# A change to a kernel

A Trainium2 kernel in Tile for eight cores. Each change is traced through the code before it is run; then its result is given, and at the end why.

## The inputs

From the reference program:

~~~python
kernel_name = 'mk_decoder_postln_d1_seqx_r8_0d24fe'
~~~

The reference program's inputs, by name, type and shape, before any split over the cores:

~~~text
x: bfloat16 [16, 100, 128]
ctx_1024: bfloat16 [16, 1444, 128]
L0_attn_Wh: bfloat16 [128, 128]
L0_attn_bh: bfloat16 [128]
L0_attn_Wq: bfloat16 [128, 128]
L0_attn_bq: bfloat16 [128]
L0_attn_Wk: bfloat16 [128, 128]
L0_attn_bk: bfloat16 [128]
L0_attn_Wv: bfloat16 [128, 128]
L0_attn_bv: bfloat16 [128]
L0_attn_beta: bfloat16 [128]
L0_attn_ln_w: bfloat16 [128]
L0_attn_ln_b: bfloat16 [128]
L0_attn_Wo: bfloat16 [128, 128]
L0_attn_bo: bfloat16 [128]
L0_xattn_qln_g: bfloat16 [128]
L0_xattn_qln_b: bfloat16 [128]
L0_xattn_kvln_g: bfloat16 [128]
L0_xattn_kvln_b: bfloat16 [128]
L0_xattn_Wq: bfloat16 [128, 128]
L0_xattn_Wk: bfloat16 [128, 128]
L0_xattn_Wv: bfloat16 [128, 128]
L0_xattn_Wg: bfloat16 [128, 128]
L0_xattn_bg: bfloat16 [128]
L0_xattn_Wo: bfloat16 [128, 128]
L0_ffn_Wr: bfloat16 [128, 8]
L0_ffn_Wg: bfloat16 [8, 128, 512]
L0_ffn_Wu: bfloat16 [8, 128, 512]
L0_ffn_Wd: bfloat16 [8, 512, 128]
~~~

## The kernel

This version passes the check below.

~~~python
import math
import numpy as np
import ml_dtypes
import concourse.tile as tile
from concourse import bass, mybir
N_CORES = 8
NB = 2
NQ = 100
C = 128
NH = 16
KEYS = 1444
NT = 11
REM = KEYS - NT * 128
NE = 8
HID = 512
EPS = 1e-5
HALF = 8 * NQ
DEPTH_SCALE = 1.0 / math.sqrt(12)
F32 = mybir.dt.float32
BF16 = mybir.dt.bfloat16
ALU = mybir.AluOpType
ACT = mybir.ActivationFunctionType
C_ID = 0
C_M144 = 128
C_HM = C_M144 + 144
C_END = C_HM + 4
def _consts():
    a = np.zeros((128, C_END), np.float32)
    a[:, C_ID:C_ID + 128] = np.eye(128)
    j = np.arange(128)
    a[:, C_M144:C_M144 + 128] = (j[:, None] % NH) == (j[None, :] % NH)
    a[:, C_M144 + 128:C_M144 + 144] = (j[:, None] % NH) == np.arange(NH)[None, :]
    for i in range(4):
        a[:, C_HM + i] = ((j % 32) // 8) == i
    return a.astype(ml_dtypes.bfloat16)
def input_shard_spec():
    ax = ("core_a", "core_b", "hbm")
    return {"x": (ax, None, None), "ctx_1024": (ax, None, None)}
def kernel(tc, ins, outs):
    nc = tc.nc
    x, ctx, out = ins["x"], ins["ctx_1024"], outs[0]
    V, S, G, T = nc.vector, nc.scalar, nc.gpsimd, nc.tensor
    consts_d = nc.inline_tensor(_consts())
    from contextlib import ExitStack
    with ExitStack() as es:
        cp = es.enter_context(tc.sbuf_pool(name="cp", bufs=1))
        wk = es.enter_context(tc.sbuf_pool(name="wk", bufs=2))
        pp = es.enter_context(tc.sbuf_pool(name="pp", bufs=4))
        ps = es.enter_context(tc.psum_pool(name="ps", bufs=2))
        def row(name):
            return ins[name][:].unsqueeze(0)
        def col(name):
            return ins[name][:].unsqueeze(1)
        xs = cp.tile([NQ, NB, C], BF16, name="xs")
        nc.sync.dma_start(out=xs[:], in_=x[:, :, :].rearrange("b n c -> n b c"))
        cst = cp.tile([128, C_END], BF16, name="cst")
        S.dma_start(out=cst[:], in_=consts_d[:])
        ident = cst[:, C_ID:C_ID + 128]
        m144 = cst[:, C_M144:C_M144 + 144]
        hmask = cst[:, C_HM:C_HM + 4]
        brow = cp.tile([1, 7, 128], BF16, name="brow")
        BK, BQ, BV, BH, BETA, BO, BG = range(7)
        for i, nm in ((BK, "attn_bk"), (BV, "attn_bv"), (BQ, "attn_bq"), (BH, "attn_bh"), (BETA, "attn_beta")):
            G.dma_start(out=brow[:, i, :], in_=row("L0_" + nm))
        wkvh = cp.tile([128, 3, 128], BF16, name="wkvh")
        wq = cp.tile([128, 128], BF16, name="wq")
        xw = cp.tile([128, 5, 128], BF16, name="xw")
        XQ, XK, XV, XG, XO = range(5)
        cx = cp.tile([128, 23, C], BF16, name="cx")
        wo = cp.tile([128, 128], BF16, name="wo")
        lnw_b = cp.tile([NQ, 128], BF16, name="lnw_b")
        lnb_b = cp.tile([NQ, 128], BF16, name="lnb_b")
        lncol = cp.tile([128, 4], BF16, name="lncol")
        def load_ctx(b, t0, n, eng):
            s0 = 12 * b + t0
            eng.dma_start(out=cx[:, s0:s0 + n, :],
                          in_=ctx[b, 128 * t0:128 * (t0 + n), :].rearrange("(p t) d -> p t d", t=n))
        V.memset(cx[:, 11, :], 0.0)
        nc.sync.dma_start(out=wkvh[:, 0, :], in_=ins["L0_attn_Wk"][:, :])
        nc.sync.dma_start(out=wq[:], in_=ins["L0_attn_Wq"][:, :])
        nc.sync.dma_start(out=wkvh[:, 1, :], in_=ins["L0_attn_Wv"][:, :])
        load_ctx(0, 0, 4, nc.sync)
        nc.sync.dma_start(out=wkvh[:, 2, :], in_=ins["L0_attn_Wh"][:, :])
        nc.sync.dma_start(out=xw[:, XK, :], in_=ins["L0_xattn_Wk"][:, :])
        nc.sync.dma_start(out=xw[:, XQ, :], in_=ins["L0_xattn_Wq"][:, :])
        nc.sync.dma_start(out=lnw_b[:], in_=ins["L0_attn_ln_w"][:].partition_broadcast(NQ))
        nc.sync.dma_start(out=lnb_b[:], in_=ins["L0_attn_ln_b"][:].partition_broadcast(NQ))
        nc.sync.dma_start(out=xw[:, XV, :], in_=ins["L0_xattn_Wv"][:, :])
        for i, nm in enumerate(["kvln_g", "kvln_b", "qln_g", "qln_b"]):
            G.dma_start(out=lncol[:, i:i + 1], in_=col("L0_xattn_" + nm))
        G.dma_start(out=brow[:, BO, :], in_=row("L0_attn_bo"))
        G.dma_start(out=brow[:, BG, :], in_=row("L0_xattn_bg"))
        nc.sync.dma_start(out=wo[:], in_=ins["L0_attn_Wo"][:, :])
        load_ctx(0, 4, 7, nc.sync)
        nc.sync.dma_start(out=xw[:, XG, :], in_=ins["L0_xattn_Wg"][:, :])
        nc.sync.dma_start(out=xw[:, XO, :], in_=ins["L0_xattn_Wo"][:, :])
        nc.sync.dma_start(out=cx[0:REM, 11, :], in_=ctx[0, 128 * NT:KEYS, :])
        nc.sync.dma_start(out=cx[64:64 + REM, 11, :], in_=ctx[1, 128 * NT:KEYS, :])
        load_ctx(1, 0, 11, nc.sync)
        wr = cp.tile([128, NE], BF16, name="wr")
        nc.sync.dma_start(out=wr[:], in_=ins["L0_ffn_Wr"][:, :])
        wg = cp.tile([128, NE, HID], BF16, name="wg")
        wu = cp.tile([128, NE, HID], BF16, name="wu")
        wd = cp.tile([128, NE, HID], BF16, name="wd")
        for h in range(2):
            e = slice(4 * h, 4 * h + 4)
            nc.sync.dma_start(out=wg[:, e, :], in_=ins["L0_ffn_Wg"][e].rearrange("e c h -> c e h"))
            nc.sync.dma_start(out=wu[:, e, :], in_=ins["L0_ffn_Wu"][e].rearrange("e c h -> c e h"))
            nc.sync.dma_start(out=wd[:, e, :].rearrange("p e (t c) -> p e t c", t=4),
                              in_=ins["L0_ffn_Wd"][e].rearrange("e (p t) c -> p e t c", t=4))
        ones = cp.tile([1, 2 * NQ], BF16, name="ones")
        V.memset(ones[:], 1.0)
        vo = cp.tile([NQ, NB, 144], BF16, name="vo")
        V.memset(vo[:, :, 128:144], 1.0)
        tw = cp.tile([1, 4], F32, name="tw")
        S.activation(tw[:, 0:1], ones[:, 0:1], ACT.Sigmoid)
        vext = cp.tile([128, 24, NH, 9], BF16, name="vext")
        V.memset(vext[:, 0:11, :, 8], 1.0)
        V.memset(vext[:, 12:23, :, 8], 1.0)
        for s_, k0 in ((11, 0), (23, 64)):
            G.memset(vext[:, s_, :, :], 0.0)
            G.memset(vext[k0:k0 + REM, s_, :, 8], 1.0)
        xhT = cp.tile([128, 23, 128], BF16, name="xhT")
        neghalf = cp.tile([128, 4], F32, name="neghalf")
        V.memset(neghalf[:], -0.5)
        epsc = cp.tile([128, 2], F32, name="epsc")
        V.memset(epsc[:, 0:1], EPS)
        V.memset(epsc[:, 1:2], EPS * EPS / (1.0 + EPS))
        Pb = [cp.tile([128, HALF + 28], BF16, name="P%d" % i) for i in range(4)]
        for i in range(4):
            G.memset(Pb[i][:, HALF:HALF + 28], 0.0)
        def psm(nm="mm", shape=(128, 512), dt=F32):
            return ps.tile(list(shape), dt, name=nm, tag="mm", bufs=2)
        def psp(nm="pp", shape=(128, 512), dt=F32):
            return ps.tile(list(shape), dt, name=nm, tag="pp", bufs=1)
        def pss():
            return ps.tile([128, 2, 512], F32, name="ss", tag="ss")
        def bn(src, nm):
            st = wk.tile([NQ, 6], F32, name="st" + nm)
            mv = wk.tile([NQ, 2], F32, name="mv" + nm)
            V.bn_stats(st[:], src)
            V.bn_aggr(mv[:], st[:])
            return mv
        def rsqrt(dst, var, eps):
            p, n = var.shape[0], var.shape[1]
            ve = wk.tile([128, 4], F32, name="ve")
            G.tensor_scalar_add(ve[0:p, 0:n], var, eps)
            G.tensor_tensor(out=dst, in0=ve[0:p, 0:n], in1=neghalf[0:p, 0:n], op=ALU.pow)
        xT = cp.tile([128, NB, NQ], BF16, name="xT")
        ks = cp.tile([NQ, NB, 128], BF16, name="ks")
        qT = cp.tile([128, NB, NQ], BF16, name="qT")
        hw = cp.tile([NQ, NB, 128], F32, name="hw")
        hb = cp.tile([NQ, NB, 128], F32, name="hb")
        hmf = cp.tile([128, 4], F32, name="hmf")
        wkm = cp.tile([128, 4, 128], BF16, name="wkm")
        A = cp.tile([128, 4, 512], BF16, name="A")
        wT = cp.tile([128, 3, 128], BF16, name="wT")
        lnf = cp.tile([128, 4], F32, name="lnf")
        Us = [[cp.tile([128, 400], BF16, name="U%d%d" % (b, g)) for g in range(4)] for b in range(NB)]
        x1s = [cp.tile([NQ, 128], F32, name="x1_%d" % b) for b in range(NB)]
        gates = [cp.tile([NQ, 128], F32, name="gate%d" % b) for b in range(NB)]
        x2s = [cp.tile([NQ, 128], F32, name="x2_%d" % b) for b in range(NB)]
        x2bs = [cp.tile([NQ, 128], BF16, name="x2b_%d" % b) for b in range(NB)]
        x2Ts = [cp.tile([128, NQ], BF16, name="x2T_%d" % b) for b in range(NB)]
        xcs = [cp.tile([128, NE, NQ], BF16, name="xc_%d" % b) for b in range(NB)]
        D = {}
        def phase_a(b):
            xb = xs[:, b, :]
            p2 = psm()
            T.matmul(p2[:, 0:144], lhsT=ks[:, b, :], rhs=vo[:, b, :], start=True, stop=True)
            M = wk.tile([128, 144], BF16, name="M")
            V.tensor_mul(M[:], p2[:, 0:144], m144)
            yield "kv"
            p3 = psm()
            T.matmul(p3[0:NQ, 0:144], lhsT=qT[:, b, :], rhs=M[:], start=True, stop=True)
            yield "num"
            r = wk.tile([NQ, 16], F32, name="rden")
            V.reciprocal(r[:], p3[0:NQ, 128:144])
            at = wk.tile([NQ, 128], F32, name="at")
            V.tensor_mul(at[:].rearrange("p (m h) -> p m h", h=NH),
                         p3[0:NQ, 0:128].rearrange("p (m h) -> p m h", h=NH),
                         r[:].unsqueeze(1).to_broadcast([NQ, 8, NH]))
            mv = bn(at[:], "a")
            rs = wk.tile([NQ, 1], F32, name="rsa")
            rsqrt(rs[:], mv[:, 1:2], EPS)
            yield "stat"
            V.scalar_tensor_tensor(at[:], in0=at[:], scalar=mv[:, 0:1], in1=hw[:, b, :],
                                   op0=ALU.subtract, op1=ALU.mult)
            yield "stt"
            if b:
                weights_c([1, 2])
                yield
            gt = wk.tile([NQ, 128], BF16, name="gt")
            V.scalar_tensor_tensor(gt[:], in0=at[:], scalar=rs[:], in1=hb[:, b, :], op0=ALU.mult, op1=ALU.add)
            yield "gt"
            if b:
                pb = phase_b(0)
                pull(pb)
                yield
                pull(pb, 5)
                yield
                yield
            p4 = psm()
            T.matmul(p4[0:NQ, 0:128], lhsT=ones[:, 0:NQ], rhs=brow[:, BO, :], start=True, stop=False)
            pg = psm("gTp", (128, NQ), BF16)
            T.transpose(pg[:], gt[:], ident[0:NQ, 0:NQ])
            yield "T"
            gT = wk.tile([128, NQ], BF16, name="gT")
            V.tensor_copy(gT[:], pg[:])
            yield "gT"
            if b:
                yield
            T.matmul(p4[0:NQ, 0:128], lhsT=gT[:], rhs=wo[:], start=False, stop=True)
            yield "wo"
            y = wk.tile([NQ, 128], F32, name="ya")
            V.scalar_tensor_tensor(y[:], in0=p4[0:NQ, 0:128], scalar=0.0, in1=xb, op0=ALU.max, op1=ALU.add)
            mv = bn(y[:], "b")
            r2 = wk.tile([NQ, 2], F32, name="r2")
            rsqrt(r2[:, 0:1], mv[:, 1:2], EPS * EPS / (1.0 + EPS))
            rsqrt(r2[:, 1:2], mv[:, 1:2], EPS)
            yield "stat2"
            if b:
                yield
                yield
            z = wk.tile([NQ, 128], BF16, name="z")
            V.tensor_scalar(z[:], y[:], mv[:, 0:1], r2[:, 0:1], op0=ALU.subtract, op1=ALU.mult)
            yield "z"
            if b:
                yield
            pz = psm("zTp", (128, NQ), BF16)
            T.transpose(pz[:], z[:], ident[0:NQ, 0:NQ])
            yield "zT"
            qn = wk.tile([128, NQ], BF16, name="qn")
            V.tensor_scalar(qn[:], pz[:], lnf[:, 2:3], lnf[:, 3:4], op0=ALU.mult, op1=ALU.add)
            D["a", b] = (y, mv, r2, qn)
            yield "qn"
        def make_u(b):
            qn = D["a", b][3]
            ups = []
            for g in range(4):
                up = psm()[:] if g < 2 or b else u2[:, g % 2, :]
                for i in range(4):
                    T.matmul(up[:, NQ * i:NQ * i + NQ], lhsT=A[:, g, 128 * i:128 * i + 128], rhs=qn[:],
                             start=True, stop=True)
                if b == 0 and g % 2 == 0:
                    u2 = pss()
                    S.copy(out=Us[b][g][:], in_=up[:, 0:400])
                else:
                    V.tensor_copy(Us[b][g][:], up[:, 0:400])
                yield
        def phase_b(b):
            y, mv, r2, qn = D["a", b]
            V.tensor_scalar(x1s[b][:], y[:], mv[:, 0:1], r2[:, 1:2], op0=ALU.subtract, op1=ALU.mult)
            p6 = psm()
            T.matmul(p6[0:NQ, 0:128], lhsT=ones[:, 0:NQ], rhs=brow[:, BG, :], start=True, stop=False)
            T.matmul(p6[0:NQ, 0:128], lhsT=qn[:], rhs=wT[:, 1, :], start=False, stop=True)
            yield
            yield
            S.activation(gates[b][:], p6[0:NQ, 0:128], ACT.Tanh, scale=0.5)
            G.tensor_scalar(gates[b][:], gates[b][:], 1.0, 0.5, op0=ALU.add, op1=ALU.mult)
            yield
        groups = {0: (0, 2), 6: (2, 2), 1: (4, 4), 2: (8, 4), 3: (12, 4), 4: (16, 4), 5: (20, 3)}
        def pbn(gi, t):
            t0, n = groups[gi]
            if t == 0:
                D["p", gi] = (wk.tile([128, 4, 6], F32, name="cst6"), wk.tile([128, 4, 2], F32, name="cmv", bufs=3),
                              wk.tile([128, 4], F32, name="crs", bufs=3))
            if t < n:
                V.bn_stats(D["p", gi][0][:, t, :], cx[:, t0 + t, :])
        def paggr(gi):
            t0, n = groups[gi]
            st, mv, rs = D["p", gi]
            for t in range(n):
                V.bn_aggr(mv[:, t, :], st[:, t, :])
            rsqrt(rs[:, 0:n], mv[:, 0:n, 1], EPS)
        def pnorm(gi, half):
            t0, n = groups[gi]
            st, mv, rs = D["p", gi]
            if half == 0:
                D["xh", gi] = wk.tile([128, 4, 128], BF16, name="xh")
            xh = D["xh", gi]
            for t in range(2 * half, min(n, 2 * half + 2)):
                eng = V if gi in (0, 6) else G
                eng.tensor_scalar(xh[:, t, :], cx[:, t0 + t, :], mv[:, t, 0:1], rs[:, t:t + 1],
                                  op0=ALU.subtract, op1=ALU.mult)
        def ptrans(gi):
            t0, n = groups[gi]
            pt = psp("xhTp", (128, 4, 128), BF16)
            for t in range(n):
                T.transpose(pt[:, t, :], D["xh", gi][:, t, :], ident)
                if t == n - 1:
                    V.tensor_scalar(xhT[:, t0:t0 + n, :], pt[:, 0:n, :], lnf[:, 0:1], lnf[:, 1:2],
                                    op0=ALU.mult, op1=ALU.add)
                    if gi == 2:
                        V.memset(xhT[:, 11, REM:64], 0.0)
                        V.memset(xhT[:, 11, 64 + REM:128], 0.0)
                yield
        def vproj(gi):
            t0, n = groups[gi]
            pv = psp()
            for t in range(n):
                T.matmul(pv[:, 128 * t:128 * t + 128], lhsT=xhT[:, t0 + t, :], rhs=wT[:, 0, :], start=True, stop=True)
                if t < n - 1:
                    yield
            m = 3 if gi == 2 else n
            V.tensor_copy(vext[:, t0:t0 + m, :, 0:8],
                          pv[:, 0:128 * m].rearrange("p (t h e) -> p t h e", h=NH, e=8))
            if gi == 2:
                for s_, k0 in ((11, 0), (23, 64)):
                    V.tensor_copy(vext[k0:k0 + REM, s_, :, 0:8],
                                  pv[k0:k0 + REM, 384:512].rearrange("p (h e) -> p h e", e=8))
            yield
        SC = 1.0 / math.sqrt(8.0)
        def score(k, slot, half, parts):
            P = Pb[k % 4]
            sp = pss()
            for g2 in range(2):
                for (b, k0, kn) in parts:
                    T.matmul(sp[k0:k0 + kn, g2, 0:400], lhsT=xhT[:, slot, k0:k0 + kn],
                             rhs=Us[b][2 * half + g2][:], start=True, stop=True, tile_position=(0, k0))
            S.activation(P[:, 0:HALF].rearrange("p (g c) -> p g c", g=2), sp[:, :, 0:400], ACT.Exp, scale=SC)
        def apply(k, slot, half, parts):
            P = Pb[k % 4]
            for (b, k0, kn) in parts:
                vs = 23 if k0 else slot
                for h in range(8):
                    hh = 8 * half + h
                    T.matmul(acc[:, b, 9 * hh:9 * hh + 9], lhsT=P[:, NQ * h:NQ * h + 128],
                             rhs=vext[:, vs, hh, :], start=(k == 0 and h == 0),
                             stop=(slot == (11 if b == 0 else 22)), skip_group_check=True)
        def layernorm(y, dsts):
            mv = bn(y, "c")
            rs = wk.tile([NQ, 1], F32, name="rsc")
            rsqrt(rs[:], mv[:, 1:2], EPS)
            yield 2
            for d in dsts:
                V.tensor_scalar(d, y, mv[:, 0:1], rs[:], op0=ALU.subtract, op1=ALU.mult)
        def post_attn(b):
            t9 = acc[0:NQ, b, :].rearrange("q (h e) -> q h e", e=9)
            r = wk.tile([NQ, NH], F32, name="rx")
            V.reciprocal(r[:], t9[:, :, 8])
            yg = wk.tile([NQ, NH, 8], F32, name="yg")
            V.tensor_mul(yg[:], t9[:, :, 0:8], r[:].unsqueeze(2).to_broadcast([NQ, NH, 8]))
            yb = wk.tile([NQ, 128], BF16, name="yb")
            V.tensor_mul(yb[:], yg[:].rearrange("q h e -> q (h e)"), gates[b][:])
            yield 1
            py = psm("yTp", (128, NQ), BF16)
            T.transpose(py[:], yb[:], ident[0:NQ, 0:NQ])
            yield 0
            yT = wk.tile([128, NQ], BF16, name="yT")
            V.tensor_copy(yT[:], py[:])
            yield 1
            po = psm()
            T.matmul(po[0:NQ, 0:128], lhsT=yT[:], rhs=wT[:, 2, :], start=True, stop=True)
            yield 0
            y = wk.tile([NQ, 128], F32, name="yx")
            V.tensor_add(y[:], po[0:NQ, 0:128], x1s[b][:])
            yield from layernorm(y[:], [x2bs[b][:], x2s[b][:]])
            yield 1
        def route(b):
            px = psm("x2Tp", (128, NQ), BF16)
            T.transpose(px[:], x2bs[b][:], ident[0:NQ, 0:NQ])
            yield 0
            V.tensor_copy(x2Ts[b][:], px[:])
            yield 1
            pr = psm()
            T.matmul(pr[0:NQ, 0:NE], lhsT=x2Ts[b][:], rhs=wr[:], start=True, stop=True)
            yield 0
            mx = wk.tile([NQ, 8], F32, name="mx")
            V.max(mx[:], pr[0:NQ, 0:NE])
            nm = wk.tile([NQ, 1], F32, name="nmx")
            V.tensor_scalar(nm[:], mx[:, 0:1], mx[:, 1:2], -0.5, op0=ALU.add, op1=ALU.mult)
            mk = wk.tile([NQ, NE], F32, name="mk")
            V.tensor_scalar(mk[:], pr[0:NQ, 0:NE], mx[:, 1:2], 0.5 * DEPTH_SCALE, op0=ALU.is_ge, op1=ALU.mult)
            yield 1
            th = wk.tile([NQ, NE], F32, name="th")
            S.activation(th[:], pr[0:NQ, 0:NE], ACT.Tanh, bias=nm[:])
            yield 1
            cw = wk.tile([NQ, NE], BF16, name="cw")
            V.scalar_tensor_tensor(cw[:], in0=th[:], scalar=1.0, in1=mk[:], op0=ALU.add, op1=ALU.mult)
            dg = wk.tile([NQ, NE, NQ], BF16, name="dg")
            for k in range(2):
                V.tensor_mul(dg[:, 4 * k:4 * k + 4, :], ident[0:NQ, 0:NQ].unsqueeze(1).to_broadcast([NQ, 4, NQ]),
                             cw[:, 4 * k:4 * k + 4].unsqueeze(2).to_broadcast([NQ, 4, NQ]))
                yield 1
                pc = psm()
                T.matmul(pc[:, 0:400], lhsT=x2bs[b][:], rhs=dg[:, 4 * k:4 * k + 4, :].rearrange("q e n -> q (e n)"),
                         start=True, stop=True)
                yield 0
                dst = xcs[b][:, 4 * k:4 * k + 4, :].rearrange("c e n -> c (e n)")
                if b == 1:
                    S.copy(out=dst, in_=pc[:, 0:400])
                else:
                    V.tensor_copy(dst, pc[:, 0:400])
                yield 1
        def lagged(g):
            for lag in g:
                for _ in range((lag or 0) + 1):
                    yield
        mine = [cp.tile([NQ, C], BF16, name="mine%d" % b) for b in range(NB)]
        def ffn(b):
            xT2, xc = x2Ts[b], xcs[b]
            po = psm("facc")
            hs = {}
            def gu(e):
                pgu = pss()
                for t in range(4):
                    T.matmul(pgu[:, 0, NQ * t:NQ * t + NQ], lhsT=wg[:, e, t::4], rhs=xT2[:], start=True, stop=True)
                for t in range(4):
                    T.matmul(pgu[:, 1, NQ * t:NQ * t + NQ], lhsT=wu[:, e, t::4], rhs=xc[:, e, :], start=True, stop=True)
                sg = wk.tile([128, 400], BF16, name="sg")
                S.activation(sg[:], pgu[:, 0, 0:400], ACT.Silu)
                hh = wk.tile([128, 400], BF16, name="hh")
                V.tensor_mul(hh[:], sg[:], pgu[:, 1, 0:400])
                hs[e] = hh
            def down(e):
                for t in range(4):
                    T.matmul(po[0:NQ, 0:128], lhsT=hs[e][:, NQ * t:NQ * t + NQ], rhs=wd[:, e, 128 * t:128 * t + 128],
                             start=(e == 0 and t == 0), stop=(e == NE - 1 and t == 3))
            for e in range(NE):
                gu(e)
                yield
                if e:
                    down(e - 1)
            yield
            down(NE - 1)
            y = wk.tile([NQ, 128], F32, name="yf")
            V.tensor_add(y[:], po[0:NQ, 0:128], x2s[b][:])
            yield from layernorm(y[:], [mine[b][:]])
            yield
        def weights_a():
            for i in range(4):
                S.mul(wkm[:, i, :], xw[:, XK, :], hmf[:, i:i + 1])
        def weights_b():
            for gp in range(2):
                pa = pss()
                for g2 in range(2):
                    g = 2 * gp + g2
                    T.matmul(pa[:, g2, :], lhsT=xw[32 * g:32 * g + 32, XQ, :],
                             rhs=wkm[32 * g:32 * g + 32, :, :].rearrange("p i d -> p (i d)"),
                             start=True, stop=True, tile_position=(32 * g, 0))
                S.copy(out=A[:, 2 * gp:2 * gp + 2, :], in_=pa[:])
        def weights_c(ks_):
            pt = psm("wTp", (128, 3, 128), BF16)
            for k in ks_:
                T.transpose(pt[:, k, :], xw[:, (XV, XG, XO)[k], :], ident)
            S.copy(out=wT[:, ks_[0]:ks_[-1] + 1, :], in_=pt[:, ks_[0]:ks_[-1] + 1, :])
        def pull(g, n=1):
            for _ in range(n):
                if next(g, "end") == "end":
                    return
        def chain(*gs):
            for g in gs:
                yield from g
        man = es.enter_context(tc.manual_schedule())
        V.tensor_copy(hmf[:], hmask)
        ptx = psm("xTp", (128, NB, NQ), BF16)
        for b in range(NB):
            T.transpose(ptx[:, b, :], xs[:, b, :], ident[0:NQ, 0:NQ])
        V.tensor_copy(xT[:], ptx[:])
        pkv = [pss() for b in range(NB)]
        def proj(b, i, wi, rows):
            o = pkv[b][0:NQ, 0 if i < 2 else 1, 128 * (i % 2):128 * (i % 2) + 128]
            T.matmul(o, lhsT=xT[:, b, :], rhs=wkvh[:, wi, :], start=True, stop=False)
            for j, rr in enumerate(rows):
                T.matmul(o, lhsT=ones[:, 0:NQ], rhs=brow[:, rr, :], start=False, stop=(j == len(rows) - 1))
            return o
        ko = proj(0, 0, 0, [BK])
        S.activation(ks[:, 0, :], ko, ACT.Sigmoid)
        vp = psm("vp")
        T.matmul(vp[0:NQ, 0:128], lhsT=xT[:, 0, :], rhs=wkvh[:, 1, :], start=True, stop=False)
        T.matmul(vp[0:NQ, 0:128], lhsT=ones[:, 0:NQ], rhs=brow[:, BV, :], start=False, stop=True)
        V.tensor_copy(vo[:, 0, 0:128], vp[0:NQ, 0:128])
        pq = psm("pq")
        T.matmul(pq[:, 0:200], lhsT=wq[:], rhs=xT[:].rearrange("c b q -> c (b q)"), start=True, stop=False)
        T.matmul(pq[:, 0:200], lhsT=brow[:, BQ, :], rhs=ones[:], start=False, stop=True)
        S.activation(qT[:].rearrange("c b q -> c (b q)"), pq[:, 0:200], ACT.Sigmoid)
        a0 = phase_a(0)
        pull(a0)
        k1 = proj(1, 0, 0, [BK])
        S.activation(ks[:, 1, :], k1, ACT.Sigmoid)
        S.activation(tw[:, 1:2], epsc[0:1, 0:1], ACT.Exp)
        weights_a()
        pbn(0, 0)
        pbn(0, 1)
        pull(a0)
        h0 = proj(0, 3, 2, [BH, BETA])
        pull(a0)
        V.tensor_mul(hw[:, 0, :], h0, lnw_b[:])
        G.tensor_copy(lnf[:], lncol[:])
        G.tensor_scalar_mul(lnf[:, 2:3], lnf[:, 2:3], (1.0 + EPS) ** -0.5)
        pull(a0)
        V.tensor_mul(hb[:, 0, :], h0, lnb_b[:])
        paggr(0)
        pull(a0)
        pull(a0)
        pbn(6, 0)
        pull(a0)
        pull(a0)
        pbn(6, 1)
        weights_b()
        vh = psp("vh")
        for (c0, wi, rows) in ((0, 1, [BV]), (128, 2, [BH, BETA])):
            o = vh[0:NQ, c0:c0 + 128]
            T.matmul(o, lhsT=xT[:, 1, :], rhs=wkvh[:, wi, :], start=True, stop=False)
            for rr in rows:
                T.matmul(o, lhsT=ones[:, 0:NQ], rhs=brow[:, rr, :], start=False, stop=(rr == rows[-1]))
        weights_c([0])
        pull(a0)
        S.copy(out=vo[:, 1, 0:128], in_=vh[0:NQ, 0:128])
        V.tensor_mul(hw[:, 1, :], vh[0:NQ, 128:256], lnw_b[:])
        V.tensor_mul(hb[:, 1, :], vh[0:NQ, 128:256], lnb_b[:])
        pnorm(0, 0)
        pull(a0)
        paggr(6)
        for _ in ptrans(0):
            pass
        pull(a0)
        pull(a0)
        pbn(1, 0)
        pbn(1, 1)
        a1 = phase_a(1)
        pull(a1)
        mu0 = make_u(0)
        pull(mu0)
        pull(mu0)
        pbn(1, 2)
        pull(mu0, 9)
        pbn(1, 3)
        paggr(1)
        pnorm(6, 0)
        pull(a1)
        acc = ps.tile([128, 2, 144], F32, name="acc", tag="acc", bufs=1)
        steps = []
        for t in range(NT):
            for half in range(2):
                steps.append((t, half, [(0, 0, 128)]))
        for half in range(2):
            steps.append((11, half, [(0, 0, 64), (1, 64, 64)]))
        for t in range(NT):
            for half in range(2):
                steps.append((12 + t, half, [(1, 0, 128)]))
        fill = {}
        def at(k, g, n=100):
            for i in range(k, k + n):
                fill.setdefault(i, []).append(g)
        def call(f, *args):
            f(*args)
            yield
        def twice(g):
            while next(g, "end") != "end":
                next(g, "end")
                yield
        at(0, twice(ptrans(6)), 1)
        at(1, twice(vproj(0)), 1)
        at(2, twice(vproj(6)), 1)
        at(1, chain(a1, make_u(1)))
        at(30, phase_b(1))
        for g in range(1, 6):
            j = 8 * g
            if g > 1:
                for t in range(4):
                    at(j - 16 + t, call(pbn, g, t), 1)
                at(j - 12, call(paggr, g), 1)
            at(j - 10 if g > 1 else 0, call(pnorm, g, 0), 1)
            at(j - 9 if g > 1 else 0, call(pnorm, g, 1), 1)
            at(j - 8 if g > 1 else 3, twice(ptrans(g)), 2)
            at(j - 4 if g > 1 else 6, twice(vproj(g)), 2)
        at(26, lagged(chain(post_attn(0), route(0))))
        for k, st in enumerate(steps):
            score(k, *st)
            if k >= 2:
                apply(k - 2, *steps[k - 2])
            for g in fill.get(k, []):
                pull(g)
        for k in (44, 45):
            apply(k, *steps[k])
        for k in range(46, 90):
            for g in fill.get(k, []):
                pull(g)
        S.activation(tw[:, 3:4], epsc[0:1, 0:1], ACT.Silu)
        f0 = ffn(0)
        c1 = chain(post_attn(1), route(1))
        pull(c1)
        for _ in range(14):
            pull(f0)
            pull(c1)
        pull(c1, 100)
        pull(f0, 100)
        f1 = ffn(1)
        pull(f1, 100)
        every = [cp.tile([NQ, N_CORES, C], BF16, name="every%d" % b) for b in range(NB)]
        for b in range(NB):
            with tc.collective(replica_groups=[list(range(8))], shared_outs=[every[b][:]], sems=1) as cc:
                (recv,) = cc.sems
                cc.remote_dma_broadcast_einops(every[b][:], mine[b][:], remote_sem=recv, repeat="R p f -> S p R f")
                cc.wait_inc(recv, 16, acquire=[every[b][:]])
            nc.sync.dma_start(out=out[b::2, :, :].rearrange("r n c -> n r c"), in_=every[b][:])
~~~

## The check

Each version is built for the chip and then run in the instruction-level simulator with its race detector on. The run must end, and the outputs must be finite and agree with the reference within bounds. A version can fail by a data race, a semaphore race, a deadlock, NaN or inf, wrong values, a read of memory that it has not written, or a refusal by the build. The simulator fills memory that was never written with NaN and refuses most reads of bytes that still belong to an earlier tile. Tile gives a tile its slot at its first write; tiles of one tag take their slots in the order in which the code first writes them, while other ready work may be reordered; a deadlock over slots is found when the kernel is built. The race detector takes semaphore waits and drains, with what follows from them, as order. Queue order serves between TensorE's matmuls and transposes, except in the row-tile case below; on another engine it does not order a compute instruction's write after an earlier compute instruction's read, whatever the distance. It also counts as data races, when nothing orders them, two engines on one PSUM bank and 32-partition quadrant, reads included; two matmuls from different row tiles of one tiling mode into one bank and quadrant; and two Pool instructions in which different Q7 cores both read or both write the same 16 partitions, the cores being counted from each operand's start partition. A wait on an engine's compute instruction covers its earlier compute instructions. Most reads of SBUF or PSUM bytes last written under another tensor's name are refused, padding included.

## Change 1, to the kernel above

~~~diff
--- before.py
+++ after.py
@@ -188,17 +188,11 @@
                                    op0=ALU.subtract, op1=ALU.mult)
             yield "stt"
             if b:
-                weights_c([1, 2])
                 yield
             gt = wk.tile([NQ, 128], BF16, name="gt")
             V.scalar_tensor_tensor(gt[:], in0=at[:], scalar=rs[:], in1=hb[:, b, :], op0=ALU.mult, op1=ALU.add)
             yield "gt"
             if b:
-                pb = phase_b(0)
-                pull(pb)
-                yield
-                pull(pb, 5)
-                yield
                 yield
             p4 = psm()
             T.matmul(p4[0:NQ, 0:128], lhsT=ones[:, 0:NQ], rhs=brow[:, BO, :], start=True, stop=False)
@@ -280,7 +274,7 @@
                 D["xh", gi] = wk.tile([128, 4, 128], BF16, name="xh")
             xh = D["xh", gi]
             for t in range(2 * half, min(n, 2 * half + 2)):
-                eng = V if gi in (0, 6) else G
+                eng = G if half == 0 and gi not in (0, 6) else V
                 eng.tensor_scalar(xh[:, t, :], cx[:, t0 + t, :], mv[:, t, 0:1], rs[:, t:t + 1],
                                   op0=ALU.subtract, op1=ALU.mult)
         def ptrans(gi):
@@ -487,8 +481,6 @@
         h0 = proj(0, 3, 2, [BH, BETA])
         pull(a0)
         V.tensor_mul(hw[:, 0, :], h0, lnw_b[:])
-        G.tensor_copy(lnf[:], lncol[:])
-        G.tensor_scalar_mul(lnf[:, 2:3], lnf[:, 2:3], (1.0 + EPS) ** -0.5)
         pull(a0)
         V.tensor_mul(hb[:, 0, :], h0, lnb_b[:])
         paggr(0)
@@ -499,6 +491,8 @@
         pull(a0)
         pbn(6, 1)
         weights_b()
+        S.copy(out=lnf[:], in_=lncol[:])
+        S.mul(lnf[:, 2:3], lnf[:, 2:3], (1.0 + EPS) ** -0.5)
         vh = psp("vh")
         for (c0, wi, rows) in ((0, 1, [BV]), (128, 2, [BH, BETA])):
             o = vh[0:NQ, c0:c0 + 128]
@@ -555,17 +549,19 @@
         at(1, twice(vproj(0)), 1)
         at(2, twice(vproj(6)), 1)
         at(1, chain(a1, make_u(1)))
+        at(21, call(weights_c, [1, 2]))
+        at(23, phase_b(0))
         at(30, phase_b(1))
         for g in range(1, 6):
             j = 8 * g
             if g > 1:
                 for t in range(4):
-                    at(j - 16 + t, call(pbn, g, t), 1)
-                at(j - 12, call(paggr, g), 1)
-            at(j - 10 if g > 1 else 0, call(pnorm, g, 0), 1)
-            at(j - 9 if g > 1 else 0, call(pnorm, g, 1), 1)
-            at(j - 8 if g > 1 else 3, twice(ptrans(g)), 2)
-            at(j - 4 if g > 1 else 6, twice(vproj(g)), 2)
+                    at(max(j - 18, 0) + t, call(pbn, g, t), 1)
+                at(max(j - 14, 4), call(paggr, g), 1)
+            at(j - 12 if g > 1 else 0, call(pnorm, g, 0), 1)
+            at(j - 11 if g > 1 else 1, call(pnorm, g, 1), 1)
+            at(j - 8 if g > 1 else 4, twice(ptrans(g)), 2)
+            at(j - 4 if g > 1 else 7, twice(vproj(g)), 2)
         at(26, lagged(chain(post_attn(0), route(0))))
         for k, st in enumerate(steps):
             score(k, *st)
~~~

### Trace

1. Hunks in order.
 - `phase_a`, b=1: drops `weights_c([1, 2])` and all of `phase_b(0)` with its pulls, and keeps one bare yield at each place. This touches `wT[:,1:3]`, `x1s[0]`, `gates[0]` and tag `mm`.
 - `pnorm`: half 1 of groups 1 to 5 moves from `G` to `V`, touching tile `xh`.
 - Prologue: the two GpSimd writes of `lnf` go away.
 - After `weights_b()`: `S.copy` and `S.mul` write `lnf`.
 - Fill table: `weights_c` at 21, `phase_b(0)` at 23; the times of `pbn`, `paggr`, `pnorm`, `ptrans(1)` and `vproj(1)` change. Tags `cst6`, `cmv`, `crs`, `xh`, `pp`.

2. Is `lnf` written before its first read? The pulls of `a0` are: 1 kv, 2 num, 3 stat, 4 stt, 5 gt, 6 T, 7 gT, 8 wo. Then come `pbn(6, 1)`, `weights_b()` and the new `lnf` writes. Pull 9 is stat2, 10 is z, 11 is zT, 12 is qn. The first readers are `ptrans(0)` (`lnf[:, 0:1]`), between pulls 10 and 11, and `V.tensor_scalar(qn[:], pz[:], lnf[:, 2:3], ...)` at pull 12. Both follow `S.mul(lnf[:, 2:3], ...)`, so every column is written first.

3. Is the new ScalarE pair legal and ordered? `lncol` is bf16 in SBUF, filled by four GpSimd DMAs; `lnf` is fp32 SBUF at partition 0. Copying and multiplying by a constant run on ScalarE, with fp32 arithmetic inside. `S.mul` reads what `S.copy` wrote on the same engine, and the queue alone would not make that safe, but Tile tracks RAW on the tile and emits the semaphores. The neighbours are the `S.copy` of `A` before and of `wT[:,0]` after; they share no bytes with `lnf`. Those DMAs wait on nothing computed, so the ACT queue is only delayed.

4. When does `a1` run now? For b=1 the yields are kv, num, stat, stt, bare, gt, bare, T, gT, bare, wo, stat2, bare, bare, z, bare, zT, qn: 18. Two are pulled before the loop, and pull n falls at k=n-2, so `D["a", 1]` is set at k=16. `make_u(1)` then yields at k=17, 18, 19, 20. `score(22)` needs `Us[1][0..1]` and `score(23)` needs `Us[1][2..3]`; all were written by k=20.

5. Do the inputs of `phase_b(0)` survive until k=23? It reads `y`, `mv`, `r2` and `qn` from `D["a", 0]`, tags `ya`, `mvb`, `r2`, `qn` with bufs=2. Could `a1` need their slots? Each of these names is made once per `phase_a`, so twice in all: b=1 takes slot 1 and nothing takes slot 0 again. Would tags go by the Python variable, so that `mv` of calls "a" and "b" shared two slots? Then the `mv` of `a0` held until k=23 would leave `a1` only the other slot. The list `Pb = [cp.tile(..., name="P%d" % i) ...]` in a bufs=1 pool keeps four tiles live together, which only works with the tag taken from `name`. So `mva` and `mvb` are separate.

6. Who reads `wT[:,1:3]` and the results? `weights_c([1, 2])` runs once at k=21; later pulls find the generator ended. At k=23 `phase_b(0)` writes `x1s[0]` and `p6`, with `rhs=wT[:, 1, :]`. k=24 is idle; k=25 writes `gates[0]`. `post_attn(0)` starts at k=26 and reads `gates[0]` then; `wT[:,2]` and `x1s[0]` are read at k=31 and 32. `acc` for b=0 is complete with `apply(23)` at k=25. Producers precede consumers.

7. Does tag `mm` (two slots) lock up?
 - At k=6 `p4` and `pg` take both slots; the preceding `p3` was read at k=1 and the `make_u(0)` tile before the loop. `pg` is read at k=7, `p4` at k=10, and no `mm` tile is made between.
 - `pz` is written at k=15 and read at k=16. `make_u(1)` makes one at each of k=17 to 20 and copies it out at once. The tile of `weights_c` at 21 is likewise copied at once.
 - `p6` is held from k=23 to 25. `make_u(1)` is over and `py` comes only at k=28, so no third tile comes ahead of the `Tanh`.
 - Later, `phase_b(1)` holds its `p6` from 30 to 32. `py` was read at 29, and `po` takes the other slot at 31 and is read at 32.
 No slot wait points forward in program order.

8. Tag `pp` has one buffer. Its users in the loop up to k=13 are: ptrans(6) k=0, vproj(0) k=1, vproj(6) k=2, ptrans(1) k=4 and 5, vproj(1) k=7 and 8, ptrans(2) k=8 and 9, vproj(2) k=12 and 13. The clash at k=8 is the suspicion. `fill[8]` lists g=1 before g=2, and the second pull of `twice(vproj(1))` does t=2, t=3 and the `V.tensor_copy`. The bank is thus evacuated in program order before the first transpose of group 2, and that transpose waits on VectorE with nothing looping back. Group 3 has 16, 17 and 20, 21; group 5 has 32, 33 and 36, 37.

9. Statistics for each group. g=2: `pbn` at k=0..3, `paggr` at 4, `pnorm` at 4 and 5; in `fill[4]` the `paggr` entry is registered before `pnorm`. g=3: 6..9, 10, 12, 13. g=5: 22..25 (t=3 writes nothing as n=3), 26, 28, 29. Slots by first write in the order 0, 6, 1, 2, 3, 4, 5: `cst6` of group 2 reuses group 6's, whose `paggr` ran before the loop. `cmv` and `crs` (3 buffers) of group 2 reuse group 0's, finished; group 4's at k=18 reuse group 1's, last read at k=1.

10. `xh` has two slots. Group 1 at k=0 reuses group 0's, transposed before the loop; group 2 at k=4 reuses group 6's, transposed at k=0; group 3 at k=12 reuses group 1's, read by k=5; group 5 at k=28 reuses group 3's, read by k=17. GpSimd writes t=0,1 and VectorE t=2,3: disjoint bytes, and `ptrans` depends on both. `rs` comes from GpSimd's `pow` and VectorE waits for it through Tile's semaphore. The operands are all SBUF from partition 0, so no quadrant mismatch and no PSUM on GpSimd.

11. Deadlines. Group 1 `xhT` is done at k=5 and first scored at k=8; its `vext` at k=8, applied at k=10. Group 2: 9 against 16, and 13 against 18. Group 3: 17 against 24. Group 5: 33 against 40, and 37 against 42. The zeroing of `xhT[:, 11, ...]` runs at k=9, before `score(22)`.

12. Weighing: no read precedes its write, no slot wait runs forward, and the arithmetic stays the same up to engine rounding. The riskiest new access is `phase_b(0)` at k=23, reading `a0`'s tiles long after `a1` ran; it is closed by the two allocations per name with bufs=2, and for `p6` by the lack of another `mm` tile before k=28. The forecast is a pass.

Verdict before the run: it passes the check (chance of passing: 88 in 100).

### Result

The version passed the check.

## Why change 1 passed

A near version read memory that it had not written, or went out of bounds:

~~~text
concourse.bass_interp.WorkerFailure: Worker process crashed during simulation: 1 (exit code 1), 2 (exit code 1), 3 (exit code 1), 4 (exit code 1), 5 (exit code 1), 6 (exit code 1), 7 (exit code 1), 8 (exit code 1)
Worker 1 raised RuntimeError: Attempt to read data for sbuf tensor U13_204 (id: 49) accessed memory that's uninitialized
(The other workers' errors are in this exception's `raised`, and on stderr.)
~~~

From that version to this one:

~~~diff
--- before.py
+++ after.py
@@ -189,5 +189,4 @@
             yield "stt"
             if b:
-                weights_c([1, 2])
                 yield
             gt = wk.tile([NQ, 128], BF16, name="gt")
@@ -195,9 +194,4 @@
             yield "gt"
             if b:
-                pb = phase_b(0)
-                pull(pb)
-                yield
-                pull(pb, 5)
-                yield
                 yield
             p4 = psm()
@@ -555,5 +549,7 @@
         at(1, twice(vproj(0)), 1)
         at(2, twice(vproj(6)), 1)
-        at(2, chain(a1, make_u(1)))
+        at(1, chain(a1, make_u(1)))
+        at(21, call(weights_c, [1, 2]))
+        at(23, phase_b(0))
         at(30, phase_b(1))
         for g in range(1, 6):
~~~

The deadline that the near version missed is that of `Us[1][3]`. The first 22 entries of `steps` cover tiles 0 to 10, so steps 22 and 23 are the shared tile 11. `score(23)` has half 1 and reads `Us[1][2]` and `Us[1][3]` for b=1. The loop calls `score` before it pulls `fill[k]`, so U13 must be written by the pulls of k=22.

`phase_a(1)` now has 18 yields. Two are pulled before the loop, and `at(1, chain(a1, make_u(1)))` puts pull 3 at k=1. The 18th therefore falls at k=16, and `make_u(1)` writes its four tiles at k=17, 18, 19 and 20, three steps before `score(23)`.

The near version kept three yields around `phase_b(0)`, 20 in all, and started at `at(2, ...)`. Its 20th pull falls at k=19 and its four tiles at k=20 to 23, so U13 would be written just after `score(23)` read it. Its message names `U13_204` as uninitialized.

Order in the code decides this, because Tile makes a read wait only for writes issued before it. That rule comes from the code and the message. The moved `phase_b(0)` also meets its deadline: it writes `gates[0]` at k=25 and `post_attn(0)` reads it at k=26.

On a chip. No chip run of this version is shown, and a pass in the simulator leaves that open.

The trace in hindsight. Step 4 decided it: 18 yields, `make_u(1)` at k=17 to 20, and `score(23)` reading U13 afterwards. The near version's message confirms that this count matters. Step 12 names `phase_b(0)` as the riskiest access, while the run that failed broke on step 4's read; both were traced and closed.

Step 5 rested on a guess, that tags follow the `name` string, inferred from `Pb`. The pass agrees with it but does not isolate it. The slot counts for `mm`, `pp`, `xh`, `cmv` and `crs` in steps 7 to 10 recount correctly, and the pass leaves none of those doubts open.

To carry over. When yields are removed from, or a start step is changed for, a generator pulled once per loop step, recount the step at which its last write is issued against the first reader, noting whether the reader is called before that step's pulls.
